# A change to a kernel

A Trainium2 kernel in raw Bass. Each change is traced through the code before it is run; then its result is given, and at the end why.

## The inputs

The reference program's inputs, by name, type and shape:

~~~text
L0_attn_a_x: float32 [4, 2048, 256]
L0_attn_a_Wq: float32 [256, 256]
L0_attn_a_bq: float32 [256]
L0_attn_a_Wk: float32 [256, 256]
L0_attn_a_bk: float32 [256]
L0_attn_a_Wv: float32 [256, 256]
L0_attn_a_bv: float32 [256]
L0_attn_a_Wo: float32 [256, 256]
L0_attn_a_bo: float32 [256]
L0_attn_b_W_KQV: float32 [768, 256]
L0_attn_b_W_O: float32 [256, 256]
L0_ffn_scores: float32 [1024, 8]
L0_ffn_expert_weights: float32 [1024, 2]
L0_ffn_expert_indices: int32 [1024, 2]
L0_ffn_w1: float32 [8, 256, 1024]
L0_ffn_w2: float32 [8, 1024, 256]
L0_ffn_bias: float32 [256]
~~~

## The kernel

This version passes the check below. Parts that the changes do not touch are left out, as marked.

~~~python
import itertools
from contextlib import ExitStack
import numpy as np
import concourse.bass as bass
from concourse import mybir
F32 = mybir.dt.float32
F32R = mybir.dt.float32r
BF16 = mybir.dt.bfloat16
I32 = mybir.dt.int32
ALU = mybir.AluOpType
ACT = mybir.ActivationFunctionType
AX_X = mybir.AxisListType.X
P = 128
B, L, D = 4, 2048, 256
H, DH = 16, 16
KD = D // P
TT = L // P
QW = 512
NQ = L // QW
E, FF, TOPK = 8, 1024, 2
FT = 1024
NFT = FT // P
NF = FF // P
ET = 2 * P
WIDE, NARROW = 8, 7
ETILES = WIDE + NARROW
ROW_SLOTS = WIDE * ET + NARROW * P
ZERO_PIECES = ROW_SLOTS // P
def rows_needed():
    worst = 0
    for rests in itertools.combinations_with_replacement((0, 1, P, P + 1, ET - 1), E):
        whole = (FT * TOPK - sum(rests)) // ET
        if whole < 0:
            continue
        small = sum(1 for r in rests if 0 < r <= P)
        pairs = max(0, NARROW - small) // 2
        worst = max(worst, whole + sum(1 for r in rests if r > P) + max(0, small - NARROW) - pairs)
    return worst
assert rows_needed() <= WIDE
def tile_order():
    wide, narrow, found = iter(range(WIDE)), iter(range(WIDE, ETILES)), []
    for i in range(ETILES):
        found.append(next(narrow) if i % 2 else next(wide))
    return found
TILE = tile_order()
HALVES = [2 if t < WIDE else 1 for t in TILE]
FIRST_SLOT = [t * ET if t < WIDE else WIDE * ET + (t - WIDE) * P for t in TILE]
def halves_to(ly, i):
    return ly * sum(HALVES) + sum(HALVES[:i])
J = NFT * TOPK
ROUTED = 2
EPS = 1e-5
NEWTON = 3
NORM_FROM = (0, 1, 2, 6, 9, 12, 15, 15)
SPLIT_AT = (0, 1, 2, 5, 6)
ROWS_AT = (0, 1, 2, 6, 7)
WHOLE = 5
MASKED = -1e30
LOWEST = -3.0e38
NB = 2 * B
PAIRS = H // 2
NG = NB * PAIRS
SLOTS = 3
RING = 3
PBUF = 6
ACCS = 3
CH = 4
CW = CH * P
PROD = 3 * DH
POS = PROD
MAX = PROD + 4
ROWS = MAX + 2
HALF = P // 2
T_POS, T_ZERO, T_ONE, T_SLOPE, T_NEG = 0, 4, 12, 16, 16 + 2 * H
T_ROWS = 16 + 4 * H
STEP = [slot for qt in reversed(range(NQ)) for slot in
        [[(qt, kb, 0, 0)] for kb in range(4 * qt + 1)] +
        [[(qt, 4 * qt + 1, P, 0), (qt, 4 * qt + 3, 3 * P, 3 * P)], [(qt, 4 * qt + 2, 2 * P, 0)]]]
UNIT = [slot for qt in reversed(range(NQ)) for slot in
        [[(qb, kc, QW, 0)] for qb in range(4 * qt, 4 * qt + 4) for kc in range(qt)] +
        [[(4 * qt + 3, qt, QW, 0)], [(4 * qt + 2, qt, 3 * P, 0), (4 * qt, qt, P, 3 * P)], [(4 * qt + 1, qt, 2 * P, 0)]]]
STEPS = len(STEP)
assert STEPS == len(UNIT) == 36
HI_UNITS = sum(1 for slot in UNIT if slot[0][0] >= TT // 2)
FIRST_UNITS = list(range(HI_UNITS, STEPS)) + list(range(HI_UNITS))
FIRST_LO = next(n for n, slot in enumerate(STEP) if slot[0][0] == 1)
def value_groups():
    groups = []
    for qt in reversed(range(NQ)):
        at = [n for n, slot in enumerate(STEP) if slot[0][0] == qt]
        while at:
            n = 3 if len(at) == 3 else 2
            groups.append(at[:n])
            at = at[n:]
    return groups
GROUP = value_groups()
GROUPS = len(GROUP)
GROUP_OF = {n: i for i, steps in enumerate(GROUP) for n in steps}
CYCLE = 4
CYCLES = STEPS // CYCLE
def value_slots():
    ready = [CYCLE * c + half for c in range(CYCLES + 1) for half in range(2)]
    found, k = {}, 0
    for i, steps in enumerate(GROUP):
        while ready[k] < steps[-1] + (k % 2 == 0):
            k += 1
        found[k], k = i, k + 1
    return found
GROUP_AT = value_slots()
assert len(GROUP_AT) == GROUPS and GROUP_AT[2 * CYCLES] == GROUPS - 1 and 0 not in GROUP_AT
LAST_GROUP = {qt: max(i for i, steps in enumerate(GROUP) if STEP[steps[0]][0][0] == qt) for qt in range(NQ)}
LAST_QT = {i: qt for qt, i in LAST_GROUP.items()}
C_HI, C_LO = 29, 7
BETA_SLOTS = CYCLES * PAIRS
Y_SLOTS = (8, 12, 16, 20, 28, 32, 36, 40, 48, 57, 59, 61, 67, 68, 69, 70)
Y_ALONE = (8, 10, 12, 14, 22, 24, 26, 28, 37, 38, 39, 40, 45, 47, 49, 51)
EX_AFTER = (NG // 2 - 1, NG - 4)
LAST = NB - 1
EX_UNITS = (B, LAST)
F_SLOTS = tuple(k for k in range(BETA_SLOTS) if k not in Y_SLOTS)
def slot_step(k):
    return CYCLE * k
def batch_jobs(beta):
    f = beta + 1 if beta + 1 < NB else None
    r = beta - 1 if beta > 0 else None
    out = []
    def rows(f, c, t):
        first = CYCLE * ((t + 7) // CYCLE) + CYCLE - 1
        at = [first + CYCLE * k for k in ROWS_AT]
        at = [n + 2 if n % STEPS == STEPS - 1 else n for n in at]
        return [(t, ("ld", f, c, 0))] + [(n, ("ln", f, c, i)) for i, n in enumerate(at)] + [(at[2] + 2, ("lp", f, c, 0))]
    if f is not None:
        at = [slot_step(k) for k in F_SLOTS]
        for c in range(NQ):
            x0, x1, at = at[0], at[1], at[2:]
            nxt = (f, c + 1) if c + 1 < NQ else (f + 1, 0)
            if nxt[0] < NB:
                out += rows(nxt[0], nxt[1], x1 + 2)
            out += [(x0, ("xt", f, c, 0)), (x0 + 1, ("xs", f, c, 0))]
            out += [(x1, ("xt", f, c, 1)), (x1 + 1, ("xs", f, c, 1)), (x1 + 3, ("cs", f, c, 0))]
            for kind, u in TURN[c]:
                if kind == "v":
                    out += [(at[0], ("v", f, c, u))]
                    at = at[1:]
                else:
                    q1 = at[1]
                    out += [(at[0], ("qk", f, c, 2 * u)), (q1, ("qk", f, c, 2 * u + 1)),
                            (q1 + 2, ("sw", f, c, u)), (q1 + 3, ("sp", f, c, u)), (q1 + 10, ("st", f, c, u))]
                    at = at[2:]
    if r is not None:
        out += [(8, ("rl", r, 0, 0)), (18, ("rs", r, 0, 0))]
        out += [(15 + i, ("rc", r, 0, i)) for i in range(RECIP_PARTS)]
        free = 19
        for c in range(NQ):
            y_at = [slot_step(k) for k in (Y_SLOTS if f is not None else Y_ALONE)[CH * c:CH * (c + 1)]]
            out += [(max(y_at[0] - 20, free), ("bl", r, c, 0)), (y_at[0] - 10, ("bm", r, c, 0))]
            done = y_at[CH - 1] + 3
            free = done + (13 if routed(r, c) else 2)
            for i in range(CH):
                out += [(y_at[i], ("y", r, c, i)), (y_at[i] + 2, ("ba", r, c, i))]
# ... lines 161 to 165 left out
RECIP_PARTS = 2
SCATTER_GAP = (5, 3)
WCOLS = KD * 3 * D
TURN = [(("qk", 0), ("qk", 1), ("v", 0), ("qk", 2), ("v", 1), ("qk", 3), ("v", 2), ("v", 3))] * (NQ - 1) + \
       [(("qk", 0), ("qk", 1), ("v", 0), ("qk", 2), ("v", 1), ("qk", 3), ("v", 2), ("v", 3))]
def routed(r, c):
    return r % B == ROUTED and c < FT // CW
def in_order(timed):
    return [job for _, job in sorted(timed, key=lambda x: x[0])]
def stack_loads(g):
    return 8 if g < NG // 2 else 7 if g < NG // 2 + SLOTS else 6
def jobs_of(g):
    steps = [[] for _ in range(STEPS)]
    beta, p = divmod(g, PAIRS)
    for t, job in sorted(batch_jobs(beta), key=lambda x: x[0]):
        assert t < STEPS * PAIRS or beta in (-1, NB)
        if t // STEPS == p:
            steps[t % STEPS].append(job)
    for ly in range(2):
        for i in range(TOPK * NFT):
            at = MIX_STEP + CYCLE * i
            if g == EX_AFTER[ly] + 1 + at // STEPS:
                steps[at % STEPS].append(("fm", ly, 0, i))
        for i in range(TOPK * NFT):
            at = GATHER_STEP + 4 * i
            if g == EX_AFTER[ly] + 1 + at // STEPS:
                steps[at % STEPS].append(("fg", ly, 0, i))
    if g == EX_AFTER[0] + 3:
        steps[34].append(("fo", 0, 0, 0))
    if g == EX_AFTER[0] or g == EX_AFTER[1]:
        steps[FETCH_STEP].append(("xw", EX_AFTER.index(g), 0, 0))
    if g == NG - 1:
        for n, job in LAST_JOBS:
            steps[n].append(job)
    if g == NG - 2:
        for n, c in LAST_ROWS:
            steps[n].append(("zr", LAST, c, 0))
            steps[n + 5].append(("zx", LAST, c, 0))
    for at, kind, i in NEXT_WEIGHTS:
        if g == at // STEPS:
            steps[at % STEPS].append((kind, B, 0, i))
    if 1 <= g <= ZERO_PIECES:
        steps[20].append(("xz", 0, 0, g - 1))
    if g + 2 < NG:
        for k in range(stack_loads(g + 2)):
            steps[min(3 + 3 * k, 24) if (g + 2) % PAIRS else 18 + 2 * k].append(("sl", g + 2, k, 0))
    if g + 1 < NG:
        steps[C_HI - 3].insert(0, ("cd", g + 1, 1, 0))
        steps[C_HI].insert(0, ("c", g + 1, 1, 0))
    steps[C_LO - 3].insert(0, ("cd", g, 0, 0))
    steps[C_LO].insert(0, ("c", g, 0, 0))
    return steps
NEXT_WEIGHTS = ((2 * STEPS + 30, "wl", 0), (3 * STEPS + 10, "wp", 0), (3 * STEPS + 22, "wp", 1), (4 * STEPS + 30, "ws", 0))
GATHER_STEP, MIX_STEP, FETCH_STEP = 3, 41, 12
LAST_ROWS = ((8, 3), (14, 2), (20, 1), (26, 0))
LAST_JOBS = ((4, ("zl", 0, 0)), (6, ("zc", 0, 0)), (6, ("zs", 0, 0)), (7, ("zb", 3, 0)), (9, ("zb", 2, 0)),
             (10, ("zm", 3, 0)), (13, ("zb", 1, 0)), (13, ("zm", 2, 0)), (31, ("fo", 0, 0)), (16, ("zb", 0, 0)),
             (17, ("zm", 1, 0)), (18, ("zm", 0, 0)), (20, ("zt", 3, 0)), (21, ("zq", 3, 0)), (21, ("zq", 3, 1)), (21, ("zq", 3, 2)), (21, ("zq", 3, 3)), (28, ("z", 3, 0)),
             (28, ("z", 3, 1)), (29, ("za", 3, 0)), (29, ("za", 3, 1)), (28, ("zt", 2, 0)), (30, ("zq", 2, 0)), (30, ("zq", 2, 1)), (30, ("zq", 2, 2)), (30, ("zq", 2, 3)),
             (32, ("z", 3, 2)), (32, ("z", 3, 3)), (33, ("za", 3, 2)), (33, ("za", 3, 3)))
LAST_JOBS = tuple((n, (kind, LAST, c, i)) for n, (kind, c, i) in LAST_JOBS)
LAST_ORDER = (("zq", 1, 0), ("zq", 1, 1), ("za", 2, 0), ("zq", 1, 2), ("za", 2, 1), ("zq", 1, 3), ("za", 2, 2), ("zq", 0, 0),
              ("za", 2, 3), ("zq", 0, 1), ("za", 1, 0), ("zq", 0, 2), ("za", 1, 1), ("zq", 0, 3), ("za", 1, 2), ("za", 1, 3),
              ("za", 0, 0), ("za", 0, 1), ("za", 0, 2), ("za", 0, 3))
JOBS = [jobs_of(g) for g in range(NG)]
def first_jobs():
    def units(c, u):
        return [("qk", 0, c, 2 * u), ("qk", 0, c, 2 * u + 1), ("sp", 0, c, u), ("st", 0, c, u)]
    ahead, values, beside = [], [], []
    for c in range(NQ):
        ahead += [("ln", 0, c, i) for i in range(len(NORM_FROM))]
        ahead += [("xt", 0, c, 0), ("xt", 0, c, 1)] + units(c, 0) + units(c, 1)
        values += [("v", 0, c, i) for i in range(CH)]
        beside += units(c, 2) + units(c, 3)
    return ahead, values[:-CH], beside + values[-CH:]
AHEAD, VALUES, BESIDE = first_jobs()
BEFORE = AHEAD + VALUES + BESIDE
NEXT_ROWS = [("ln", 1, 0, i) for i in range(len(NORM_FROM))]
RING_JOBS = ("xt", "qk", "v", "y")
BESIDE_JOBS = [j for j in BESIDE if j[0] in RING_JOBS]
def has_job(g, n):
    return any(j[0] in RING_JOBS for j in JOBS[g][n])
def ring_uses():
    seq = [j for j in BEFORE if j[0] in RING_JOBS]
    for g in range(NG):
        for n in range(0, STEPS, CYCLE):
            heads = [("s", g, n + i, u) for i in range(CYCLE) for u in range(2)]
            seq += heads[:1] + [j for j in JOBS[g][n] if j[0] in RING_JOBS] + heads[1:]
    return seq
PLACE = {j: i for i, j in enumerate(ring_uses())}
JOB_PLACE = {j: i for i, j in enumerate([x for x in ring_uses() if x[0] != "s"])}
def stack_count(g):
    first = 6 - stack_loads(0) if g % SLOTS == 0 else 3
    return 32 * (first + sum(stack_loads(k) for k in range(g % SLOTS, g + 1, SLOTS)))
LOW_LOADS = 32 * (3 + stack_loads(0))
def unit_place(g, n):
    return STEPS * g + (n if g else FIRST_UNITS.index(n))
def build(nc, x_in, w_a, wo_a, bqk_a, bv_a, bo_a, w_b, wo_b, tri_in, ramp_in, cos_t, sin_t, rows_in_t,
          ident_in, sel_in, mask_in, ident64_in, e_w, e_idx, w1, w2, fbias, out):
    x_a = nc.dram_tensor("x_after_a", (B * L, D), F32, kind="Internal").ap()
    x_raw = nc.dram_tensor("x_before_ffn", (FT, D), F32, kind="Internal").ap()
    xs = nc.dram_tensor("rows_by_expert", (ROW_SLOTS, D), F32, kind="Internal").ap()
    ys = nc.dram_tensor("ffn_by_expert", (ROW_SLOTS, D), F32, kind="Internal").ap()
    parts_d = nc.dram_tensor("parts", (2, 2, 2, D, L), F32, kind="Internal").ap()
    o_d = nc.dram_tensor("o_sums", (2, H, DH + 1, L), F32, kind="Internal").ap()
    r_d = nc.dram_tensor("recips", (2, H, L), F32, kind="Internal").ap()
    c_d = nc.dram_tensor("maxima", (2, P, 4 * TT // 2), F32, kind="Internal").ap()
    w_d = nc.dram_tensor("next_weights", (2, P, WCOLS), F32, kind="Internal").ap()
    rows_d = nc.dram_tensor("rows_copy", (T_ROWS, L), F32, kind="Internal").ap()
    with ExitStack() as ctx:
        def sb(name, shape, dt=F32):
            return ctx.enter_context(nc.sbuf_tensor(name, shape, dt))
        def sem(name):
            return ctx.enter_context(nc.semaphore(name))
# ... lines 280 to 339 left out
        def scratch(i, n):
            return probs_f[:, QW * i:QW * i + n]
        tri, all_ones = scratch(1, P), scratch(2, P)
        def table_scratch(at, n):
            return bk[:, 2, :, :].rearrange("p k n -> p (k n)")[:, at:at + n]
        onehot, before, rank, ranks, totals = (table_scratch(E * J * i, E * J).rearrange("p (e j) -> p e j", e=E)
                                               for i in range(5))
# ... lines 347 to 352 left out
        ps_p = ctx.enter_context(nc.psum_tensor("ps_p", [P, 4, QW], F32))
        ps_r = ctx.enter_context(nc.psum_tensor("ps_r", [P, RING, QW], F32))
        ps_acc = ctx.enter_context(nc.psum_tensor("ps_acc", [P, QW], F32))
        def ring(i):
            return ps_r[:, i % RING, :]
        def p1_banks(g, n):
            return slice(2 * (n % 2), 2 * (n % 2) + 2)
        def block_bank(g, n, u):
            return ring(PLACE[("s", g, n, u)])
        def as_rows(t):
            return t.rearrange("p k (t d) -> p (k t) d", d=D)
# ... lines 364 to 366 left out
        EARLY, LATE_ROW = H - 2, DH * (H - 2 - PAIRS)
        def late_banks(c):
            return ps_p[:, 0:2, :] if c else ps_r[:, 0:2, :]
        def last_bank(n):
            if n < CH:
                return ps_p[:, 2 + n % 2, 0:D]
            return (ps_p[:, 2, 0:D], ps_p[:, 3, 0:D], ps_r[:, 2, 0:D])[(n - CH) % 3]
# ... lines 374 to 468 left out
        CONSTS = 16 * 10
        def evac_index(g, qt):
            return NQ * g + NQ - 1 - qt
        def stores_of(j, n):
            return (n + ACCS - 1 - j) // ACCS
        def step_width(n):
            return sum(QW - q0 for _, _, q0, _ in STEP[n])
        def groups_to(at):
            g, n = divmod(at, STEPS)
            return GROUPS * g + GROUP_OF[n] + 1
        def unit_index(f, c, u):
            return (f * NQ + c) * 4 + u if f else u // 2 * 2 * NQ + 2 * c + u % 2
        def x_rows(f, c):
            return xl[:, :, :] if f or c == 0 else as_rows(swp[:, :, :]) if c == NQ - 1 else xb[:, CH * (c - 1):CH * c, :]
        def x_turned(f, c, i):
            if f:
                return xT[:, :, :]
            return hid_f[:, 2 * QW * c:2 * QW * (c + 1)].rearrange("p (k n) -> p k n", k=KD)[:, :, D * i:D * (i + 1)]
        def without_bias(f, c):
            last = B + ROUTED
            return 0 if f < last else CH * (min(c, FT // CW) if f == last else FT // CW)
        def free_before(g):
            return PLACE[("s", g, 0, 0)]
        def steps_to(w, nth):
            whole = 0 if w else min(nth, WHOLE)
            return NORM_FROM[-1] * whole + 3 * (nth - whole)
        block = ctx.enter_context(nc.Block())
        @block.sync
        def _(sp):
            def rows_of(x, b, c):
                return x[b * L + c * CW:b * L + (c + 1) * CW, :].rearrange("(t p) d -> p t d", p=P)
# ... lines 500 to 513 left out
            def load_rows(stack, first, src, done):
                n = src.shape[0] // 2
                for u in range(2):
                    lo = HALF * u + first
                    sp.dma_start(stack[lo:lo + n, :].bitcast(F32), src[n * u:n * (u + 1), :]).then_inc(done, 16)
            def table(first, n):
                return rows_d[first:first + 2 * n, :]
            def stack_piece(g, k):
                s, beta, p = g % SLOTS, g // PAIRS, g % PAIRS
                i, j = k % 2, k // 2
                return (qs, ks)[i][s], DH * j, parts_d[beta % 2, i, ((0, 0, 1), (0, 1, 0))[i][j], 2 * DH * p:2 * DH * (p + 1), :]
            def load_first_stack(chunks, done):
                c = chunks.stop - 1
                for i in range(2):
                    sp.wait_ge(parts_st[i], 32 * (c + 1))
                cols = slice(chunks.start * QW, chunks.stop * QW)
                for k in range(6):
                    stack, first, src = stack_piece(0, k)
                    load_rows(stack[:, cols], first, src[:, cols], done)
            def load_stack(g, k):
                s, beta, p = g % SLOTS, g // PAIRS, g % PAIRS
                if p == 0 and k == 0:
                    for i in range(2):
                        sp.wait_ge(parts_st[i], 32 * (2 * NQ * (beta + 1) - 1 if beta else NQ))
                if p == PAIRS // 2 and k == 0:
                    for i in range(2):
                        sp.wait_ge(parts_st[i], 32 * 2 * NQ * (beta + 1))
                if g >= SLOTS and k == 0:
                    for u in range(2):
                        sp.wait_ge(s_mm[u], STEPS * (g - SLOTS + 1))
# ... lines 544 to 552 left out
            def job(kind, f, c, i):
                ly, b = divmod(f, B)
                if kind == "ld":
                    k = 4 * f + c - 1 if f > 1 or c else 0
                    sp.wait_ge(job_mm, JOB_PLACE[("xt", k // 4, k % 4, 1)] + 1)
                    if ly and routed(f, c):
                        sp.wait_ge(ffn_stored, 16)
                    elif ly:
                        sp.wait_ge(x_done, 16 * (NQ * (f - B) + c + 1))
                    sp.dma_start(xl[:, :, :], rows_of((x_in, x_a)[ly], b, c)).then_inc(xl_in, 16)
                elif kind == "cs" and ly:
                    if c:
                        sp.wait_ge(qk_split, 2 * unit_index(f, c, 0))
                    for j, t in enumerate((cos_t, sin_t)):
                        sp.dma_start(cs[:, j, :], t[:, c * QW:(c + 1) * QW]).then_inc(cs_in, 16)
                elif kind == "sw" and ly:
                    at = unit_index(f, c, i)
                    sp.wait_ge(ring_used, PLACE[("qk", f, c, 2 * i + 1)] + 1)
# ... lines 571 to 599 left out
                elif kind == "bl":
# ... lines 601 to 607 left out
                    if n:
                        sp.wait_ge(job_mm, JOB_PLACE[("y", (n - 1) // NQ, (n - 1) % NQ, CH - 1)] + 1)
                        sp.wait_ge(x_done, 16 * n)
                        if n % NQ and routed(f, c - 1):
                            sp.wait_ge(xf_ready, CH * (c + (ly * FT // CW)))
                    cols = slice(c * QW, (c + 1) * QW)
# ... lines 614 to 633 left out
                elif kind == "ws":
                    sp.wait_ge(next_split, KD)
                    for j, w in enumerate((next_high, next_low)):
                        sp.dma_start(w_d[j], w).then_inc(next_stored, 16)
                elif kind == "zl":
                    for j in range(ACCS):
                        sp.wait_ge(o_st[j], 64 * stores_of(j, NQ * (NG - 1)))
                    src = o_d[f % 2, 0:EARLY, DH, :].rearrange("h (a n) -> h a n", n=D)
                    sp.dma_start(lr[0:8 * EARLY, :], src).then_inc(z_sums, 16)
                elif kind == "zs":
                    sp.wait_ge(z_recip, 1)
                    to = r_d[f % 2, 0:EARLY].rearrange("h (a n) -> h a n", n=D)
                    sp.dma_start(to, lr[0:8 * EARLY, :]).then_inc(z_recip_st, 16)
                elif kind == "zr":
# ... lines 648 to 651 left out
                    sp.dma_start(z_rows[c], rows_of(x_a, b, c)).then_inc(z_rows_in[c], 16)
                elif kind == "zb":
                    if c == NQ - 1:
                        for j in range(2):
# ... lines 656 to 674 left out
            def store_o(g, qt):
                e = evac_index(g, qt)
                beta, p = divmod(g, PAIRS)
                sp.wait_ge(acc_out, e + 1)
                for u in range(2):
                    row = o_d[beta % 2, 2 * p + u, :, qt * QW:(qt + 1) * QW].rearrange("r (c n) -> r c n", n=P)
                    for inner in range(2):
                        to = row[:, 1:3, :] if inner else row[:, 0::3, :]
                        tile = 32 * (2 * u + inner)
                        src = acc_sb[tile:tile + DH + 1, e % ACCS, :].rearrange("p (c n) -> p c n", n=P)
                        sp.dma_start(to, src).then_inc(o_st[e % ACCS], 16)
            def expert_at(i):
                return sp.value_load(expert_of[0:1, TILE[i]:TILE[i] + 1], min_val=0, max_val=E - 1)
            def load_w1(to, e, done):
                for k in range(KD):
                    sp.dma_start(to[k], w1[bass.ds(e, 1), k * P:(k + 1) * P, :].rearrange("o p f -> p (o f)")).then_inc(done, 16)
            def load_w2(to, e, done):
                sp.dma_start(to, w2[bass.ds(e, 1), :, :].rearrange("o (f p) d -> p (o f) d", p=P)).then_inc(done, 16)
            def slots(x, i):
                return x[FIRST_SLOT[i]:FIRST_SLOT[i] + HALVES[i] * P, :].rearrange("(c p) d -> p c d", p=P)
            def store_ys(ly, i):
                sp.wait_ge(ys_out, halves_to(ly, i + 1))
                sp.dma_start(slots(ys, i), ys_sb[:, i % 2, 0:HALVES[i], :]).then_inc(ys_stored[i % 2], 16)
            def first_rows(ly):
                sp.wait_ge(table_ready, 2)
                sp.wait_ge(xs_scattered, 16 * J * (ly + 1))
                if ly:
                    sp.wait_ge(ffn_stored, 16)
                for i in range(2):
                    sp.dma_start(xs_sb[:, i, 0:HALVES[i], :], slots(xs, i)).then_inc(xs_in[i], 16)
                load_w1(w1_first, expert_at(0), w1_first_in)
            def experts(ly):
                sp.wait_ge(pv_mm, GROUPS * (EX_AFTER[ly] + 1))
                load_w2(w2_sb[0], expert_at(0), ew2_in[0])
                sp.wait_ge(qk_split, 2 * (unit_index(EX_UNITS[ly], NQ - 1, CH - 1) + 1))
# ... lines 710 to 720 left out
                    load_w2(w2_sb[i % 2], e, ew2_in[i % 2])
                    store_ys(ly, i - 2)
                store_ys(ly, ETILES - 2)
                store_ys(ly, ETILES - 1)
            def store_mixed(ly):
                sp.wait_ge(ffn_out, (ly + 1) * NFT)
                to = (x_a, out)[ly][ROUTED * L:ROUTED * L + FT, :].rearrange("(t p) d -> p t d", p=P)
                sp.dma_start(to, xb[:, :, :]).then_inc(ffn_stored, 16)
            def load_constant_rows(s, done):
                load_rows(qs[s], POS + 2, table(T_POS, 2), done)
                load_rows(ks[s], POS, table(T_POS, 2), done)
                load_rows(ks[s], MAX, table(T_ONE, 2), done)
            sp.wait_ge(first_rows_copied, 16)
            load_constant_rows(0, low_in)
            for j in AHEAD:
                job(*j)
                if j == ("st", 0, 0, 1):
                    job("ld", 1, 0, 0)
                elif j == ("st", 0, 1, 1):
                    load_first_stack(slice(0, 2), low_in)
                    sp.wait_ge(rows_copied, 16)
                    for k in range(6, stack_loads(0)):
                        load_stack(0, k)
            load_first_stack(slice(2, NQ), stack_in[0])
            load_constant_rows(1, stack_in[1])
            load_constant_rows(2, stack_in[2])
            for k in range(stack_loads(1)):
                load_stack(1, k)
            for j in BESIDE:
                job(*j)
                if j == ("st", 0, NQ - 2, 3):
                    job("cd", 0, 1, 0)
                    job("c", 0, 1, 0)
            for g in range(NG):
                if g % PAIRS == 0 and g // PAIRS == B - 1:
                    sp.wait_ge(job_mm, JOB_PLACE[("v", B - 1, NQ - 1, CH - 1)] + 1)
                    sp.wait_ge(next_stored, 32)
                    for i, w in enumerate((wqkv, wqkv_low)):
                        sp.dma_start(w[:, :, :].bitcast(F32), w_d[i].rearrange("p (k n) -> p k n", k=KD))\
                            .then_inc(weights_in, 16)
                if g % PAIRS == 0 and g // PAIRS == B + 1:
                    sp.wait_ge(job_mm, JOB_PLACE[("y", B - 1, NQ - 1, CH - 1)] + 1)
                    sp.dma_start(wo[:, :, :], wo_b.rearrange("(k p) n -> p k n", p=P)).then_inc(wo_in, 16)
                for n in range(STEPS):
                    for j in JOBS[g][n]:
                        job(*j)
                    if g < NG - 1 and n % 2 == 0 and n >= 2 and GROUP_AT.get(n // 2 - 1) in LAST_QT:
                        store_o(g, LAST_QT[GROUP_AT[n // 2 - 1]])
                    if n == 0 and g and g - 1 not in EX_AFTER:
                        store_o(g - 1, 1)
                    if n == 2 and g and g - 1 not in EX_AFTER:
                        store_o(g - 1, 0)
                if g in EX_AFTER:
                    store_o(g, 1)
                    store_o(g, 0)
                    experts(EX_AFTER.index(g))
            job("zo", LAST, 3, 0)
            job("zo", LAST, 2, 0)
            job("zo", LAST, 1, 0)
            job("zo", LAST, 0, 0)
            sp.wait_ge(x_done, 16 * NQ * NB)
            sp.wait_ge(ffn_stored, 32)
        @block.gpsimd
        def _(pool):
            pool.memset(v_head[:, 0, :, :, :], 1.0).then_inc(v_ones, 1)
            pool.memset(v_head[:, 1, :, :, :], 1.0).then_inc(v_ones, 1)
            pool.memset(zeros[:, :], 0.0).then_inc(acc_clear, 1)
            def split(high, low, x, step, nth, out_sem):
                pool.tensor_copy(high, x).then_inc(step, 1)
                pool.wait_ge(step, nth + 1)
                for h in range(0, 3 * D, D):
                    mm = pool.tensor_tensor(low[:, h:h + D], x[:, h:h + D], high[:, h:h + D].bitcast(F32), ALU.subtract)
                mm.then_inc(out_sem, 1)
            roots = 0
            def newton(w, nth, step):
                nonlocal roots
                def ordered(ins):
                    nonlocal roots
                    ins.then_inc(root_step, 1)
                    roots += 1
                    pool.wait_ge(root_step, roots)
                v, r, h = mv[:, w, :, 1], r0[:, w, :], r1[:, w, :]
                pool.wait_ge(step, steps_to(w, nth) + 3)
                ordered(pool.tensor_scalar(v, v, EPS, 1.0, ALU.add, ALU.mult))
                ordered(pool.tensor_scalar(r.bitcast(I32), v.bitcast(I32), -0.5, float(0x5F3759DF), ALU.mult, ALU.add))
                for i in range(NEWTON):
                    ordered(pool.tensor_tensor(h, r, r, ALU.mult))
                    ordered(pool.tensor_tensor(h, h, v, ALU.mult))
                    ordered(pool.tensor_scalar(h, h, -0.5, 1.5, ALU.mult, ALU.add))
                    last = pool.tensor_tensor(r, r, h, ALU.mult)
                    if i < NEWTON - 1:
                        ordered(last)
                last.then_inc(root_ready[w], 1)
            def job(kind, f, c, i):
                ly, b = divmod(f, B)
                if kind == "lp":
                    newton(0, NQ * f + c, ln_step)
                elif kind == "fp":
                    newton(1, f // B * (FT // CW) + c, f_ln_step)
                elif kind == "sp":
                    at = unit_index(f, c, i)
# ... lines 822 to 868 left out
                elif kind == "ba":
                    n = CH * (NQ * f + c) + i
                    rows = xres[:, i, :]
                    pool.wait_ge(ring_used, PLACE[("y", f, c, i)] + 1)
                    if ly and routed(f, c):
                        pool.tensor_tensor(rows, rows, y_sb[:, i % 2, :], ALU.add).then_inc(res_out, 1)
                        return
# ... lines 876 to 885 left out
                        pool.wait_ge(table_ready, 2)
                    pool.wait_ge(xf_ready, CH * (nth + 1))
                    j = c * CH * TOPK + i
                    pool.indirect_dma_start(xs[:, :], bass.IndirectOffsetOnAxis(ap=slot_of[:, j:j + 1], axis=0),
                                            xf[:, i // TOPK, :], None).then_inc(xs_scattered, 16)
            def gather(ly, i):
                if i == 0:
                    for s in range(2):
                        pool.wait_ge(ys_stored[s], 16 * ((ETILES + 1 - s) // 2) * (ly + 1))
                    pool.wait_ge(fy_mm, halves_to(ly, ETILES))
                j = i % NFT * TOPK + i // NFT
                pool.indirect_dma_start(picked[:, j, :], None, ys[:, :],
                                        bass.IndirectOffsetOnAxis(ap=slot_of[:, j:j + 1], axis=0))\
                    .then_inc(picked_in[j % TOPK], 16)
            for j in AHEAD:
                job(*j)
            pool.wait_ge(weights_in, 16)
            for k in range(KD):
                split(wqkv[:, k, :], wqkv_low[:, k, :], w_first[:, k, :], w_step, k, w_split)
            pool.wait_ge(bias_out, 1)
            pool.wait_ge(consts_in, CONSTS)
            pool.tensor_tensor(bo_f[:, :], bo_r[:, :], fb_bc[:, :], ALU.add).then_inc(bias_sum, 1)
            pool.wait_ge(bias_sum, 1)
            for j in BESIDE:
                job(*j)
            for g in range(NG):
                for n in range(STEPS):
                    for j in JOBS[g][n]:
                        job(*j)
        @block.scalar
        def _(act):
            def exp_block(g, n, u):
                w, at = step_width(n), STEPS * g + n
                if at >= PBUF:
                    act.wait_ge(pv_mm, groups_to(at - PBUF))
                act.wait_ge(s_mm[u], at + 1)
                act.activation(probs[:, at % PBUF, u, 0:w], block_bank(g, n, u)[:, 0:w], ACT.Exp)\
                    .then_inc(ring_used, 1)
            def acc_evac(g, qt):
                e = evac_index(g, qt)
                act.wait_ge(pv_mm, GROUPS * g + LAST_GROUP[qt] + 1)
                last = e - NQ * (NG - 1)
                if last >= ACCS:
                    act.wait_ge(z_moved, last - ACCS + 1)
                elif e >= ACCS:
                    act.wait_ge(o_st[e % ACCS], 64 * (e // ACCS))
                act.activation(acc_sb[:, e % ACCS, :], ps_acc[:, 0:D], ACT.Copy).then_inc(acc_out, 1)
            def value_evac(g, k):
                if k in GROUP_AT and GROUP_AT[k] in LAST_QT:
                    acc_evac(g, LAST_QT[GROUP_AT[k]])
                if k == 0 and g and g - 1 not in EX_AFTER:
                    acc_evac(g - 1, 0)
            def job(kind, f, c, i):
                if kind not in RING_JOBS:
                    return
                at = PLACE[(kind, f, c, i)]
                ly = f // B
                act.wait_ge(job_mm, JOB_PLACE[(kind, f, c, i)] + 1)
                if kind == "xt":
                    if f:
                        nth = 2 * (NQ * (f - 1) + c) + i
                        if nth:
                            act.wait_ge(xs_split, KD * nth)
                    act.activation(x_turned(f, c, i), ring(at)[:, :].rearrange("p (k n) -> p k n", k=KD),
                                   ACT.Copy).then_inc(ring_used, 1)
                elif kind == "qk":
                    u, j = divmod(i, 2)
                    unit, (half, proj) = unit_index(f, c, u), divmod(u, 2)
                    if unit >= 2 and j == 0:
                        act.wait_ge(qk_split, 2 * (unit - 1))
                    scale = 1.0 if proj else DH ** -0.5
                    to = tmp[:, unit % 2, j * D:(j + 1) * D]
                    if ly:
                        act.activation(to, ring(at)[:, 0:D], ACT.Copy, scale=scale).then_inc(ring_used, 1)
                    else:
                        act.activation(to, ring(at)[:, 0:D], ACT.Identity, bias=bqk[:, proj, half:half + 1],
                                       scale=scale).then_inc(ring_used, 1)
                elif kind == "v":
                    act.activation(v_head[:, f % 2, CH * c + i, :, 0:DH],
                                   ring(at)[:, 0:D].rearrange("p (h d) -> p h d", h=H), ACT.Copy).then_inc(ring_used, 1)
                elif kind == "y":
                    n = CH * (NQ * f + c) + i
                    if n >= 2:
                        act.wait_ge(res_out, n - 1)
                    act.activation(y_sb[:, i % 2, :], ring(at)[:, 0:D], ACT.Copy).then_inc(ring_used, 1)
            def experts(ly):
                for i in range(ETILES):
                    at = ly * ETILES + i
                    act.wait_ge(xs_turned, at + 1)
                    n = HALVES[i] * P
                    act.activation(xsT[:, i % 2, :, 0:n], ps_r[:, 2, :].rearrange("p (k n) -> p k n", k=KD)[:, :, 0:n], ACT.Copy)\
                        .then_inc(xsT_ready, 1)
                    for f in range(NF):
                        act.wait_ge(h_mm, at * NF + f + 1)
                        if f == 0 and i:
                            act.wait_ge(fy_mm, halves_to(ly, i))
                        act.activation(hid[:, f, 0:n], ps_p[:, f % 4, 0:n], ACT.Gelu).then_inc(gelu_out, 1)
                act.activation(warm[:, :], identf[:, 0:1], ACT.Exp)
            act.wait_ge(early_in, 32)
            act.activation(bqk[:, 0, :], bqk[:, 0, :], ACT.Copy, scale=DH ** -0.5).then_inc(bq_scaled, 1)
            act.wait_ge(bq_scaled, 1)
# ... lines 987 to 989 left out
            for g in range(NG):
                for n in range(0, STEPS, CYCLE):
# ... lines 992 to 1008 left out
                    else:
                        exp_block(g, n + 3, 1)
                        value_evac(g, n // 2 + 1)
                if g in EX_AFTER or g == NG - 1:
                    acc_evac(g, 0)
                if g in EX_AFTER:
                    experts(EX_AFTER.index(g))
        @block.tensor
        def _(pe):
# ... lines 1018 to 1074 left out
            def times_v(g, grp):
                beta, p = divmod(g, PAIRS)
                pe.wait_ge(ring_used, PLACE[("s", g, GROUP[grp][-1], 1)] + 1)
                for n in GROUP[grp]:
                    buf = probs[:, (STEPS * g + n) % PBUF, :, :].rearrange("p u (c n) -> p u c n", n=P)
                    for qt, kb, q0, col in STEP[n]:
                        e, first = evac_index(g, qt), q0 // P
                        if kb == 0 and e:
                            pe.wait_ge(acc_out, e)
                        at = col // P - first
                        for u in range(2):
                            for inner in range(2):
                                chunks = [c for c in ((1, 2) if inner else (0, 3)) if c >= first]
                                if not chunks:
                                    continue
                                to = [c - 1 if inner else c // 3 for c in chunks]
                                tile = 32 * (2 * u + inner)
                                src = buf[:, u, at + chunks[0]:at + chunks[-1] + 1:1 if inner else 3, :]
                                mm = pe.matmul(ps_acc[tile:tile + DH + 1, to[0] * P:(to[-1] + 1) * P],
                                               v_head[:, beta % 2, kb, 2 * p + u, :], src, start=kb == 0,
                                               stop=n == GROUP[LAST_GROUP[qt]][-1], skip_group_check=True)
                mm.then_inc(pv_mm, 1)
            def job(kind, f, c, i):
                if kind == "z":
                    last_y(c, i)
                elif kind == "zt":
                    last_sums(c)
                if kind not in RING_JOBS:
                    return
                at = PLACE[(kind, f, c, i)]
                ly = f // B
                if kind == "xt":
                    pe.wait_ge(xn_ready, CH * (NQ * f + c) + 2 * (i + 1))
                elif kind == "qk" and i == 0:
                    if f == 0:
                        pe.wait_ge(ring_used, PLACE[("xt", f, c, 1)] + 1)
                        pe.wait_ge(weights_in, 16)
                    elif c == 0:
                        pe.wait_ge(w_split, KD)
                        pe.wait_ge(weights_in, 16 + 32 * ly)
                elif kind == "y":
                    if i == 0:
                        pe.wait_ge(o_scaled, 2 * KD * (NQ * f + c + 1))
                    pe.wait_ge(wo_in, 16 * (ly + 1))
                if f and kind == "qk" and i < 2:
                    pe.wait_ge(xs_split, KD * (2 * (NQ * (f - 1) + c) + i + 1))
                if at >= RING:
                    pe.wait_ge(ring_used, at - RING + 1)
                to = ring(at)
                if kind == "xt":
                    for k in range(KD):
                        for t in range(2):
                            mm = pe.transpose(to[:, k * D + t * P:k * D + (t + 1) * P],
                                              x_rows(f, c)[:, 2 * i + t, k * P:(k + 1) * P], identf[:, :])
                elif kind == "qk":
                    u, j = divmod(i, 2)
                    half, proj = divmod(u, 2)
                    w = slice(proj * D + half * P, proj * D + (half + 1) * P)
                    for k in range(KD):
                        if f == 0:
                            mm = pe.matmul(to[:, 0:D], w_first[:, k, w], x_turned(f, c, j)[:, k, :],
                                           start=(k == 0), stop=(k == KD - 1))
                            continue
                        pe.matmul(to[:, 0:D], wqkv[:, k, w], x_high[:, j, k, :], start=(k == 0), stop=False)
                        pe.matmul(to[:, 0:D], wqkv[:, k, w], x_low[:, j, k, :], start=False, stop=False)
                        mm = pe.matmul(to[:, 0:D], wqkv_low[:, k, w], x_high[:, j, k, :], start=False, stop=(k == KD - 1))
                elif kind == "v":
                    w, j, rows = slice(2 * D, 3 * D), i // 2, slice(i % 2 * P, (i % 2 + 1) * P)
                    for k in range(KD):
                        if f == 0:
                            mm = pe.matmul(to[:, 0:D], x_turned(f, c, j)[:, k, rows], w_first[:, k, w],
                                           start=(k == 0), stop=(k == KD - 1))
                            continue
                        pe.matmul(to[:, 0:D], x_high[:, j, k, rows], wqkv[:, k, w], start=(k == 0), stop=False)
                        pe.matmul(to[:, 0:D], x_high[:, j, k, rows], wqkv_low[:, k, w], start=False, stop=False)
                        mm = pe.matmul(to[:, 0:D], x_low[:, j, k, rows], wqkv[:, k, w], start=False, stop=(k == KD - 1))
                elif kind == "y":
                    for k in range(KD):
                        mm = pe.matmul(to[:, 0:D], o_sb[:, k, i * P:(i + 1) * P], wo[:, k, :],
                                       start=(k == 0), stop=(k == KD - 1))
                mm.then_inc(job_mm, 1)
            def value_slot(g, k):
                if k in GROUP_AT:
                    times_v(g, GROUP_AT[k])
                elif k == 0 and g and g - 1 not in EX_AFTER:
                    times_v(g - 1, GROUPS - 1)
            def last_sums(c):
                e = evac_index(NG - 1, c)
                pe.wait_ge(acc_out, e + 1)
                pe.wait_ge(p1_used, STEPS * NG)
                if 0 < c < NQ - 1:
                    pe.wait_ge(z_late, CH * (NQ - 1 - c))
                src = acc_sb[:, e % ACCS, :]
                if c == 0:
                    pe.wait_ge(ring_used, len(PLACE))
                for bank in (1, 0):
                    for inner in range(2):
                        mm = pe.matmul(late_banks(c)[LATE_ROW:P, bank, inner * D:(inner + 1) * D], sel[:, bank, inner, :], src,
                                       start=True, stop=True, skip_group_check=True)
                mm.then_inc(z_moved, 1)
            def last_y(c, i):
                n = CH * (NQ - 1 - c) + i
                pe.wait_ge(z_scaled, KD * (NQ - c))
                pe.wait_ge(z_late, n + 1)
                if n == 6:
                    pe.wait_ge(ring_used, len(PLACE))
                elif n >= 2:
                    pe.wait_ge(z_out, n - 1 if n < 6 else n - 2)
                for k in range(KD):
                    mm = pe.matmul(last_bank(n), z_o[c][:, k, i * P:(i + 1) * P], wo[:, k, :], start=(k == 0),
                                   stop=(k == KD - 1))
                mm.then_inc(z_mm, 1)
            def turn_slots(ly, i):
                pe.wait_ge(xs_in[i % 2], 16 * (ly * ((ETILES + 1 - i % 2) // 2) + i // 2 + 1))
                for k in range(KD):
                    for c in range(HALVES[i]):
                        mm = pe.transpose(ps_r[:, 2, k * ET + c * P:k * ET + (c + 1) * P],
                                          xs_sb[:, i % 2, c, k * P:(k + 1) * P], identf[:, :])
                mm.then_inc(xs_turned, 1)
            def experts(ly):
                g = EX_AFTER[ly]
                pe.wait_ge(ring_used, free_before(g + 1))
                pe.wait_ge(p1_used, STEPS * (g + 2))
                turn_slots(ly, 0)
                for i in range(ETILES):
                    at = ly * ETILES + i
                    if i == 0:
                        pe.wait_ge(w1_first_in, 32 * (ly + 1))
                    else:
                        pe.wait_ge(ew1_in[i % 2], 32 * (ly * ((ETILES - i % 2) // 2) + (i - 1) // 2 + 1))
                    pe.wait_ge(xsT_ready, at + 1)
                    n = HALVES[i] * P
                    for f in range(NF):
                        if at * NF + f >= 4:
                            pe.wait_ge(gelu_out, at * NF + f - 3)
# ... lines 1210 to 1244 left out
            for n in FIRST_UNITS:
                unit(0, n)
                i, jobs, units = (n, BESIDE_JOBS, HI_UNITS) if n < HI_UNITS else (n - HI_UNITS, VALUES, STEPS - HI_UNITS)
                for j in jobs[i * len(jobs) // units:(i + 1) * len(jobs) // units]:
                    job(*j)
            for g in range(NG):
                for n in range(0, STEPS, CYCLE):
                    after_value = n > 0 and not has_job(g, n - CYCLE)
                    if has_job(g, n):
                        unit(g + 1, n, masks_first=after_value)
# ... lines 1255 to 1286 left out
                if g == NG - 1:
                    last_sums(1)
                if g in EX_AFTER or g == NG - 1:
                    times_v(g, GROUPS - 1)
                if g in EX_AFTER:
                    experts(EX_AFTER.index(g))
            for c in (2, 1, 0):
                for i in range(CH):
# ... lines 1295 to 1298 left out
        def _(dve):
# ... lines 1300 to 1302 left out
                def ordered(ins):
                    nonlocal at
                    ins.then_inc(step, 1)
                    at += 1
                    dve.wait_ge(step, at)
# ... lines 1308 to 1347 left out
            def mix(ly, i):
                k, t = divmod(i, NFT)
                if t == 0:
                    dve.wait_ge(picked_in[k], 16 * NFT * (ly + 1))
                dve.wait_ge(mixed, (ly * TOPK + k) * NFT + t + 1)
                dve.scalar_tensor_tensor(out=xb[:, t, :], in0=picked[:, t * TOPK + k, :], scalar=ewt[:, t, k:k + 1],
                                         in1=xb[:, t, :], op0=ALU.mult, op1=ALU.add).then_inc((mixed, ffn_out)[k], 1)
            def job(kind, f, c, i):
                if kind == "ln":
                    nth = NQ * f + c
                    if i == 0:
                        dve.wait_ge(xl_in if f else x_first_in[c], 16 * (nth + 1 - NQ) if f else 16)
                    (norm if nth < WHOLE else norm_split)(i, 0, nth, x_rows(f, c), x_rows(f, c), ln_step, xn_ready)
                elif kind == "rc":
                    dve.wait_ge(l_in, 16 * (f + 1))
                    n = D // RECIP_PARTS
                    dve.reciprocal(lr[:, n * i:n * (i + 1)], lr[:, n * i:n * (i + 1)]).then_inc(recip_out, 1)
                elif kind == "fn":
                    nth = f // B * (FT // CW) + c
                    if i == 0:
                        dve.wait_ge(res_out, CH * (NQ * f + c + 1))
                        if nth:
                            dve.wait_ge(xs_scattered, 16 * CH * TOPK * nth)
                        if nth == FT // CW:
                            for j in range(2):
                                dve.wait_ge(ys_stored[j], 16 * ((ETILES + 1 - j) // 2))
                    norm_split(i, 1, nth, xres, xf, f_ln_step, xf_ready)
                elif kind == "fm":
                    mix(f, i)
                elif kind == "zc":
                    dve.wait_ge(z_sums, 16)
                    dve.reciprocal(lr[0:8 * EARLY, :], lr[0:8 * EARLY, :]).then_inc(z_recip, 1)
                elif kind == "zq":
                    dve.wait_ge(z_moved, NQ - c)
                    dve.wait_ge(z_scaled, KD * (NQ - c))
                    n = CH * (NQ - 1 - c) + i
                    at = P * (i - 1 if i in (1, 2) else i // 3) + D * (i in (1, 2))
                    r = z_rl[c % 2][LATE_ROW:P, 1, i * P:(i + 1) * P]
                    dve.reciprocal(r, late_banks(c)[LATE_ROW:P, 1, at:at + P]).then_inc(z_late_r, 1)
                    dve.wait_ge(z_late_r, n + 1)
                    dve.tensor_tensor(z_o[c][LATE_ROW:P, 1, i * P:(i + 1) * P], late_banks(c)[LATE_ROW:P, 0, at:at + P], r,
                                      ALU.mult).then_inc(z_late, 1)
                elif kind == "zx":
                    dve.wait_ge(z_rows_in[c], 16)
                    dve.tensor_tensor(z_rows[c], z_rows[c],
                                      fb_bc[:, :].rearrange("p (t d) -> p t d", t=1).broadcast_to([P, CH, D]), ALU.add)\
                        .then_inc(z_bias, 1)
                elif kind == "za":
                    n = CH * (NQ - 1 - c) + i
                    dve.wait_ge(z_bias, NQ - c)
                    dve.wait_ge(z_mm, n + 1)
                    dve.tensor_tensor(z_rows[c][:, i, :], z_rows[c][:, i, :], last_bank(n), ALU.add)\
                        .then_inc(z_out, 1)
# ... lines 1401 to 1426 left out
            def routing_table():
                count = 1
                def done(ins):
                    nonlocal count
                    ins.then_inc(dve_step, 1)
                    count += 1
                    yield
                    dve.wait_ge(dve_step, count)
# ... lines 1435 to 1463 left out
                def over_tiles(x):
                    return x.rearrange("p (e o) -> p e o", o=1).broadcast_to([P, E, J])
# ... lines 1466 to 1491 left out
                yield from done(dve.tensor_tensor(odd, odd, paired, ALU.add))
                yield from done(dve.tensor_scalar(expert_f, expert_f, float(E - 1), 1.0, ALU.min, ALU.mult))
                dve.tensor_copy(expert_of[:, :], expert_f[:, 0:ETILES]).then_inc(table_ready, 1)
            for j in AHEAD + NEXT_ROWS:
# ... lines 1496 to 1509 left out
            def experts(ly):
                for i in range(ETILES):
                    s, at = i % 2, ly * ETILES + i
                    for c in range(HALVES[i]):
                        dve.wait_ge(fy_mm, halves_to(ly, i) + c + 1)
                        if c == 0 and at >= 2:
                            dve.wait_ge(ys_stored[s], 16 * (ly * ((ETILES + 1 - s) // 2) + i // 2))
                        dve.tensor_copy(ys_sb[:, s, c, :], y_bank[c]).then_inc(ys_out, 1)
                    if i == 1:
                        dve.wait_ge(xb_in, 16 * (ly + 1))
                        for t in range(NFT):
                            dve.tensor_tensor(xb[:, t, :], xb[:, t, :], fb_bc[:, :], ALU.add).then_inc(mixed, 1)
# ... lines 1522 to 1524 left out
            for g in range(NG):
                for n in range(STEPS):
                    if g + 1 < NG:
                        unit(g + 1, n)
                    for j in JOBS[g][n]:
                        job(*j)
                    if g and n % 2:
                        next(table, None)
                if g in EX_AFTER:
                    experts(EX_AFTER.index(g))
            for kind, c, i in LAST_ORDER:
                job(kind, LAST, c, i)
def kernel(**inputs):
# ... lines 1538 to 1557 left out
    cut = np.stack([head, (slopes - head).astype(np.float32)], axis=1)
# ... lines 1559 to 1567 left out
    masks = np.tile(np.stack(quarters, axis=1), (2, 1, 1))
# ... lines 1569 to 1572 left out
    def rows(v):
        return np.ascontiguousarray(np.broadcast_to(v[None, :], (P, D)))
    arrays = {
# ... lines 1576 to 1578 left out
        "ident64_in": np.tile(np.eye(HALF), (2, 1)).astype(bf),
# ... lines 1580 to 1588 left out
    for name, a in arrays.items():
        a = np.ascontiguousarray(a)
        maps[name + "_dram"] = a
        aps[name] = nc.dram_tensor(name + "_dram", a.shape, mybir.dt.from_np(a.dtype), kind="ExternalInput").ap()
    aps["out"] = nc.dram_tensor("out_dram", (B * L, D), F32, kind="ExternalOutput").ap()
# ... lines 1594 to 1597 left out
~~~

## The check

Each version is built for the chip and then run in the instruction-level simulator with its race detector on. The run must end, and the outputs must be finite and agree with the reference within bounds. A version can fail by a data race, a semaphore race, a deadlock, NaN or inf, wrong values, a read of memory that it has not written, or a refusal by the build. The simulator fills memory that was never written with NaN and refuses most reads of bytes that still belong to an earlier tile.

## Change 1, to the kernel above

~~~diff
--- before.py
+++ after.py
@@ -100,14 +100,15 @@
 CYCLES = STEPS // CYCLE
 def value_slots():
     ready = [CYCLE * c + half for c in range(CYCLES + 1) for half in range(2)]
-    found, k = {}, 0
+    found, k = {}, CARRIED_AT + 1
     for i, steps in enumerate(GROUP):
         while ready[k] < steps[-1] + (k % 2 == 0):
             k += 1
         found[k], k = i, k + 1
     return found
+CARRIED_AT = 1
 GROUP_AT = value_slots()
-assert len(GROUP_AT) == GROUPS and GROUP_AT[2 * CYCLES] == GROUPS - 1 and 0 not in GROUP_AT
+assert len(GROUP_AT) == GROUPS and GROUP_AT[2 * CYCLES] == GROUPS - 1 and min(GROUP_AT) > CARRIED_AT
 LAST_GROUP = {qt: max(i for i, steps in enumerate(GROUP) if STEP[steps[0]][0][0] == qt) for qt in range(NQ)}
 LAST_QT = {i: qt for qt, i in LAST_GROUP.items()}
 C_HI, C_LO = 29, 7
@@ -218,7 +219,7 @@
 NEXT_WEIGHTS = ((2 * STEPS + 30, "wl", 0), (3 * STEPS + 10, "wp", 0), (3 * STEPS + 22, "wp", 1), (4 * STEPS + 30, "ws", 0))
 GATHER_STEP, MIX_STEP, FETCH_STEP = 3, 41, 12
 LAST_ROWS = ((8, 3), (14, 2), (20, 1), (26, 0))
-LAST_JOBS = ((4, ("zl", 0, 0)), (6, ("zc", 0, 0)), (6, ("zs", 0, 0)), (7, ("zb", 3, 0)), (9, ("zb", 2, 0)),
+LAST_JOBS = ((5, ("zl", 0, 0)), (7, ("zc", 0, 0)), (7, ("zs", 0, 0)), (8, ("zb", 3, 0)), (9, ("zb", 2, 0)),
              (10, ("zm", 3, 0)), (13, ("zb", 1, 0)), (13, ("zm", 2, 0)), (31, ("fo", 0, 0)), (16, ("zb", 0, 0)),
              (17, ("zm", 1, 0)), (18, ("zm", 0, 0)), (20, ("zt", 3, 0)), (21, ("zq", 3, 0)), (21, ("zq", 3, 1)), (21, ("zq", 3, 2)), (21, ("zq", 3, 3)), (28, ("z", 3, 0)),
              (28, ("z", 3, 1)), (29, ("za", 3, 0)), (29, ("za", 3, 1)), (28, ("zt", 2, 0)), (30, ("zq", 2, 0)), (30, ("zq", 2, 1)), (30, ("zq", 2, 2)), (30, ("zq", 2, 3)),
@@ -768,7 +769,7 @@
                         store_o(g, LAST_QT[GROUP_AT[n // 2 - 1]])
                     if n == 0 and g and g - 1 not in EX_AFTER:
                         store_o(g - 1, 1)
-                    if n == 2 and g and g - 1 not in EX_AFTER:
+                    if n == 2 * CARRIED_AT + 2 and g and g - 1 not in EX_AFTER:
                         store_o(g - 1, 0)
                 if g in EX_AFTER:
                     store_o(g, 1)
@@ -933,7 +934,7 @@
             def value_evac(g, k):
                 if k in GROUP_AT and GROUP_AT[k] in LAST_QT:
                     acc_evac(g, LAST_QT[GROUP_AT[k]])
-                if k == 0 and g and g - 1 not in EX_AFTER:
+                if k == CARRIED_AT and g and g - 1 not in EX_AFTER:
                     acc_evac(g - 1, 0)
             def job(kind, f, c, i):
                 if kind not in RING_JOBS:
@@ -1156,7 +1157,7 @@
             def value_slot(g, k):
                 if k in GROUP_AT:
                     times_v(g, GROUP_AT[k])
-                elif k == 0 and g and g - 1 not in EX_AFTER:
+                elif k == CARRIED_AT and g and g - 1 not in EX_AFTER:
                     times_v(g - 1, GROUPS - 1)
             def last_sums(c):
                 e = evac_index(NG - 1, c)
~~~

### Trace

1. The diff, hunk by hunk.
 a. `value_slots` starts at `k = CARRIED_AT + 1` = 2. `CARRIED_AT = 1` is new, and the assert now requires `min(GROUP_AT) > CARRIED_AT`. This moves the PE slots in which value groups write `ps_acc` and raise `pv_mm`.
 b. `LAST_JOBS`: "zl" 4→5, "zc" and "zs" 6→7, "zb" 3 7→8. These touch `lr`, `r_d`, `z_sums`, `z_recip`.
 c. SP `store_o(g - 1, 0)` moves from n == 2 to n == 4 (reads `acc_sb`, raises `o_st`).
 d. ACT `acc_evac(g - 1, 0)` moves from k == 0 to k == 1 (reads `ps_acc`, raises `acc_out`).
 e. PE `times_v(g - 1, GROUPS - 1)` moves from k == 0 to k == 1 (reads `probs` and `v_head`).

2. Name order and asserts. `CARRIED_AT` is assigned before the call `GROUP_AT = value_slots()`, so the function body finds it. The groups end at steps 1,3,5,7,9,11,14 (qt 3), 16,18,20,22,25 (qt 2), 27,29,32 (qt 1), 35 (qt 0), which is 16 groups. `ready` is 0,1,4,5,8,9,12,13,16,17 and so on.
 Old slots for groups 0 to 6: 1,2,3,4,5,6,8 (slot 7 is skipped since 13 < 14).
 New: group 0 at k=2 (4 ≥ 2), then 3,4,5,6,7, and group 6 at k=8 (16 ≥ 15). From there both give 9,10,11,12,13,14,15,17,18. So `GROUP_AT[18] == 15`, the length is 16 and the minimum is 2. The asserts hold, and only groups 0 to 5 and the carried group move, each by one slot.

3. Is the order of `pv_mm` kept? The carried group 15 of g-1 runs at k=1 and group 0 of g at k=2, so after the carried group `pv_mm` is 16g and after group 0 it is 16g+1. `groups_to` and `GROUPS * g + LAST_GROUP[qt] + 1` therefore count the same groups as before. For g = 0, and where g-1 is 31 or 60 (`EX_AFTER`), slot 1 is empty; there the last group was already done by `times_v(g, GROUPS - 1)` at the end of the pass.

4. Can `ps_acc` be overwritten before it is copied? Group 0 has kb 0 of qt 3 and e = 4g, so PE does `pe.wait_ge(acc_out, e)`, that is, all evacuations through index 4g-1. Index 4g-1 is `acc_evac(g - 1, 0)`. The carried group itself waits for 4g-1 evacuations, the last of them qt 1 of g-1, at ACT slot 17 of the previous pass. ACT waits for `pv_mm` at 16g before it reads. Writer and reader of the bank stay ordered both ways.

5. Does the six-deep `probs` ring now deadlock? `exp_block` waits for `groups_to(at - PBUF)`.
 Steps 0–2 need group 14 of g-1 (16g-1, slot 17). Steps 3–5 need group 15 (16g), now at slot 1. Steps 6–7 need group 0 at slot 2, 8–9 group 1 at slot 3, 10–11 group 2 at slot 4, 12–13 group 3 at slot 5, 14–15 group 4 at slot 6, 16–17 group 5 at slot 7, 18–20 group 6 at slot 8.
 An even slot 2c is thus needed by step 4c+2: slot 2 by 6, slot 4 by 10, slot 6 by 14. Slot 8 by step 18 already had that distance. Odd slots 3, 5, 7 are needed by step 4c+4; slot 17 by step 36 (step 0 of the next pass) already had that.

6. The carried group at slot 1 is needed by step 3 of its own cycle, 4c+3, tighter than any earlier odd slot. What must PE pass before slot 1? With `RING` = 3, scores ahead wait on `ring_used, at - RING + 1`: s(3,0) waits for the exp of (1,1), s(3,1) for (2,0), and s(4,0) for (2,1). None needs an exp of step 3. Even a slot placed after every score of cycle 0 is reached with exps through step 2, which need only 16g-1. The first ring use that needs exp (3,0) belongs to cycle 1, beyond s(4,0). The exact place of `value_slot` in the cycle is in left-out lines.

7. ACT side. In the printed branch `exp_block(g, n + 3, 1)` precedes `value_evac(g, n // 2 + 1)`. So exp (3,0) and (3,1) wait for the carried group from PE, then the evacuation runs. PE at slot 2 needs that evacuation, which needs s(3,1), issued in cycle 0 by `ring_uses`. If the other branch evacuates before step 3's exps, ACT waits for the same carried group, whose inputs (exp of 35 of g-1, `acc_out` 4g-1) are already past. No cycle appears.

8. Could ACT overwrite `v_head` while the later carried group reads it? At p = 0 of batch beta the carried group reads `v_head[:, (beta-1) % 2, 0..3]`, and job "v" with f = beta+1 writes that same half. "v" has no `pv_mm` wait; it waits for `job_mm`. The first "v" comes after "xt" 0, 1 and four "qk": entry 6 of `F_SLOTS`, slot 6, step 24. PE issues the carried group in cycle 0, long before that matmul, and the Trainium skill states on TensorE that matmuls complete in program order. The `job_mm` wait therefore still covers the read.

9. SP `store_o(g - 1, 0)` at n = 4 waits for `acc_out` at 4g. Before the store, exps of step 3 use the high rows, prepared at step 29 of the previous pass; the low rows are first scored at `FIRST_LO` = 26. So SP waiting at n = 4 holds back nothing that step 3 needs. `acc_sb` reuse: e = 4g-1 has a different slot from 4g and 4g+1, and 4g+2 (qt 1) waits for `o_st` of 4g-1, stored at n = 4. The next store, qt 3 at k=8, comes at n = 18, after it.

10. Consumers of the late store. Within a step, jobs precede stores, so "zl" at step 4 would have waited on a store that SP issues afterwards. The diff puts it at 5; it waits for `64 * stores_of(j, NQ * (NG - 1))`, and the final missing store, index 251, was issued at n = 4. "rl" sits at step 8, still behind n = 4. Its wait line is left out.

11. The tail: "zl" 5, "zc" 7 on DVE after `z_sums`, "zs" 7 on SP after `z_recip`, "zb" 8. On DVE "zc" waits for a DMA issued at SP step 5, while SP step 7 waits for "zc"; this is a chain without a loop. "fm" on DVE in the last pass waits on gathers already issued in passes 61 and 62. "zm" at 10 still follows "zb" at 8.

12. Weighing. No printed line breaks an order or a count. The riskiest new access is the carried group at slot 1, the last writer before exp of step 3 may refill its `probs` buffer. It closes through the ring distance, `at - RING + 1`, and the `pv_mm` wait at 16g. What remains is the unseen PE and ACT cycle bodies, should one hard-code slot 0 or issue the odd slot late. The forecast is a pass.

Verdict before the run: it passes the check (chance of passing: 86 in 100).

### Result

The version passed the check.

## Why change 1 passed

A near version deadlocked:

~~~text
DeadlockException: Deadlock detected!
simulate(): machine quiescent with 19 timeline(s) still parked — deadlock:
  core 0 I-24962: parked on SemWait { wait: SyncWait { sync_type: semaphore, id: 153, ant_name: Some("s_mm0"), wait_mode: sem_ge_imm, wait_value: Some(2295), wait_reg: None }, receive_overhead_ns: 8 }
  core 0 I-5005: parked on SemWait { wait: SyncWait { sync_type: semaphore, id: 134, ant_name: Some("o_st2"), wait_mode: sem_ge_imm, wait_value: Some(5376), wait_reg: None }, receive_overhead_ns: 0 }
[cut]
~~~

From that version to this one:

~~~diff
--- before.py
+++ after.py
@@ -220,5 +220,5 @@
 GATHER_STEP, MIX_STEP, FETCH_STEP = 3, 41, 12
 LAST_ROWS = ((8, 3), (14, 2), (20, 1), (26, 0))
-LAST_JOBS = ((4, ("zl", 0, 0)), (6, ("zc", 0, 0)), (6, ("zs", 0, 0)), (7, ("zb", 3, 0)), (9, ("zb", 2, 0)),
+LAST_JOBS = ((5, ("zl", 0, 0)), (7, ("zc", 0, 0)), (7, ("zs", 0, 0)), (8, ("zb", 3, 0)), (9, ("zb", 2, 0)),
              (10, ("zm", 3, 0)), (13, ("zb", 1, 0)), (13, ("zm", 2, 0)), (31, ("fo", 0, 0)), (16, ("zb", 0, 0)),
              (17, ("zm", 1, 0)), (18, ("zm", 0, 0)), (20, ("zt", 3, 0)), (21, ("zq", 3, 0)), (21, ("zq", 3, 1)), (21, ("zq", 3, 2)), (21, ("zq", 3, 3)), (28, ("z", 3, 0)),
~~~

The change moves the last store of the previous pass, `store_o(g - 1, 0)`, from n == 2 to n == 4 (`2 * CARRIED_AT + 2`). In the last pass, "zl" needs that store: it waits for `64 * stores_of(j, NQ * (NG - 1))` with NG = 64. For j = 2 that is 64 × 84 = 5376, and the 84th store into that slot is index 251, which is qt 0 of pass 62. On SP the loop runs `for j in JOBS[g][n]: job(*j)` before the `store_o` lines of the same step.

The near version differs only in `LAST_JOBS`, with "zl" at step 4. SP then meets the wait before it issues the store. I-5005 shows this exactly: `o_st2` at 5376. I-24962 waits for `s_mm0` at 2295 = 36 × 63 + 27, the wait that `exp_block` makes for step 26, which is `FIRST_LO`. Likely PE lacks the low rows, because SP never reaches job "c" at step 7; the other parked instructions are cut.

With `(5, ("zl", 0, 0))` the store precedes the wait. Before the change, n == 2 came ahead of "zl" at 4. The deciding rule is in the code: an in-order queue must not wait on a semaphore that only its own later instruction raises. Moving "zl" alone was not run.

On a chip. No chip run of this version is shown, and a pass in the simulator leaves that open.

The trace in hindsight. The forecast was right. Step 10 decided it: it sets out the near version's fault, "zl" at step 4 waiting on a store that SP issues afterwards, and closes it with the move to 5. One statement is false: step 12 calls the carried group "the last writer" before its `probs` buffer is refilled, but `times_v` only reads `probs`, as step 1e says, so it is the last reader; the argument stands. The recount agrees: sixteen groups, carried group at slot 1, group 0 at slot 2, index 251, store at n = 18. Steps 6 and 7 rested on left-out PE and ACT cycle bodies and step 10 on the unseen wait of "rl"; the pass settles in the simulator that none of them deadlocks or races.

To carry over. When a store moves to a later step of an in-order queue, find every wait on its semaphore in the same queue and check that the wait stays behind it, counting the order of jobs and stores within one step.
